# Ordering the ScalarE and VectorE evacuations of the joint matmul output in the first and second SAGE layers

A Trainium2 kernel in raw Bass, reviewed for correctness before it was run.

## The reference

~~~python
import numpy as np
import jax
import jax.numpy as jnp
def _softmax(x, axis=-1):
    return jax.nn.softmax(x, axis=axis)
def _gelu(x):
    return jax.nn.gelu(x, approximate=True)
def _silu(x):
    return jax.nn.silu(x)
def _sigmoid(x):
    return jax.nn.sigmoid(x)
def _layernorm(x, axis=-1, eps=1e-05):
    m = jnp.mean(x, axis=axis, keepdims=True)
    v = jnp.var(x, axis=axis, keepdims=True)
    return (x - m) / jnp.sqrt(v + eps)
def _scatter_add(tgt, idx, src, axis=0):
    return tgt.at[idx].add(src)
def _segment_sum(src, seg, n):
    return jax.ops.segment_sum(src, seg, n)
kernel_name = 'mk_gnn_preln_d4_gnn_r16_dd3f63'
def setup_inputs(seed: int=0):
    np.random.seed(seed)
    _w = jnp.asarray
    def _rec_inputs():
        import jax
        import jax.numpy as jnp
        _gk = jax.random.key(seed)
        x = -0.0001006 + 1 * jax.random.normal(jax.random.fold_in(_gk, 1), (3125, 96), jnp.float32)
        src = jax.random.randint(jax.random.fold_in(_gk, 2), (50000,), 0, 3125, jnp.int32)
        dst = jax.random.randint(jax.random.fold_in(_gk, 3), (50000,), 0, 3125, jnp.int32)
        _o = jnp.argsort(dst, stable=True)
        src = src[_o]
        dst = dst[_o]
        edge_weight = jax.random.uniform(jax.random.fold_in(_gk, 13), (50000,), jnp.float32, 0.0, 0.999999)
        return (x, src, dst, edge_weight)
    x, src, dst, edge_weight = _rec_inputs()
    def _L0_gnn_setup():
        import jax, jax.numpy as jnp
        import numpy as np
        N_NODES = 3125
        N_EDGES = 50000
        D_MODEL = 96
        HEADS = 4
        key = jax.random.key(seed)
        ks = jax.random.split(key, 6)
        scale = 1.0 / np.sqrt(D_MODEL)
        return {'embeds': jax.random.normal(ks[0], (N_NODES, D_MODEL), dtype=jnp.float32), 'qW': jax.random.normal(ks[1], (D_MODEL, D_MODEL), dtype=jnp.float32) * scale, 'kW': jax.random.normal(ks[2], (D_MODEL, D_MODEL), dtype=jnp.float32) * scale, 'vW': jax.random.normal(ks[3], (D_MODEL, D_MODEL), dtype=jnp.float32) * scale, 'rows': jax.random.randint(ks[4], (N_EDGES,), 0, N_NODES, dtype=jnp.int32), 'cols': jax.random.randint(ks[5], (N_EDGES,), 0, N_NODES, dtype=jnp.int32)}
    _L0_gnn_all = _L0_gnn_setup()
    _L0_gnn_in = {k: v for k, v in _L0_gnn_all.items() if k in ('qW', 'kW', 'vW')}
    del _L0_gnn_all
    def _L1_gnn_setup():
        import jax, jax.numpy as jnp
        import numpy as np
        N_NODES = 3125
        N_EDGES = 50000
        D_IN = 96
        D_HID = 96
        D_OUT = 96
        EPS = 1e-12
        def _sage_pool_layer(x, src, dst, Wp, bp, Ws, Wn, b, n_nodes):
            m = jax.nn.relu(x @ Wp + bp)
            msgs = m[src]
            agg = jax.ops.segment_max(msgs, dst, num_segments=n_nodes)
            agg = jnp.where(jnp.isfinite(agg), agg, 0.0)
            return x @ Ws + agg @ Wn + b
        def _l2norm(h):
            n = jnp.linalg.norm(h, axis=1, keepdims=True)
            return h / jnp.maximum(n, EPS)
        key = jax.random.key(seed)
        ks = jax.random.split(key, 16)
        x = jax.random.normal(ks[0], (N_NODES, D_IN), dtype=jnp.float32)
        src = jax.random.randint(ks[1], (N_EDGES,), 0, N_NODES)
        dst = jax.random.randint(ks[2], (N_EDGES,), 0, N_NODES)
        s = 1.0 / np.sqrt(D_IN)
        return {'x': x, 'src': src, 'dst': dst, 'Wp1': jax.random.normal(ks[3], (D_IN, D_IN), dtype=jnp.float32) * s, 'bp1': jnp.zeros((D_IN,), jnp.float32), 'Ws1': jax.random.normal(ks[4], (D_IN, D_HID), dtype=jnp.float32) * s, 'Wn1': jax.random.normal(ks[5], (D_IN, D_HID), dtype=jnp.float32) * s, 'b1': jnp.zeros((D_HID,), jnp.float32), 'Wp2': jax.random.normal(ks[6], (D_HID, D_HID), dtype=jnp.float32) * s, 'bp2': jnp.zeros((D_HID,), jnp.float32), 'Ws2': jax.random.normal(ks[7], (D_HID, D_OUT), dtype=jnp.float32) * s, 'Wn2': jax.random.normal(ks[8], (D_HID, D_OUT), dtype=jnp.float32) * s, 'b2': jnp.zeros((D_OUT,), jnp.float32)}
    _L1_gnn_all = _L1_gnn_setup()
    _L1_gnn_in = {k: v for k, v in _L1_gnn_all.items() if k in ('Wp1', 'bp1', 'Ws1', 'Wn1', 'b1', 'Wp2', 'bp2', 'Ws2', 'Wn2', 'b2')}
    del _L1_gnn_all
    def _L2_gnn_setup():
        import jax, jax.numpy as jnp
        import numpy as np
        N_NODES = 3125
        N_EDGES = 50000
        D = 96
        key = jax.random.key(seed)
        k1, k2, k3, k4, k5, k6 = jax.random.split(key, 6)
        x = jax.random.normal(k1, (N_NODES, D), dtype=jnp.float32)
        edge_row = jax.random.randint(k2, (N_EDGES,), 0, N_NODES, dtype=jnp.int32)
        edge_col = jax.random.randint(k3, (N_EDGES,), 0, N_NODES, dtype=jnp.int32)
        edge_val = jax.random.uniform(k4, (N_EDGES,), dtype=jnp.float32)
        stdv = 1.0 / np.sqrt(D)
        weight_G = jax.random.uniform(k5, (D, D), dtype=jnp.float32, minval=-stdv, maxval=stdv)
        bias_G = jax.random.uniform(k6, (D,), dtype=jnp.float32, minval=-stdv, maxval=stdv)
        return {'x': x, 'edge_row': edge_row, 'edge_col': edge_col, 'edge_val': edge_val, 'weight_G': weight_G, 'bias_G': bias_G}
    _L2_gnn_all = _L2_gnn_setup()
    _L2_gnn_in = {k: v for k, v in _L2_gnn_all.items() if k in ('weight_G', 'bias_G')}
    del _L2_gnn_all
    def _L3_gnn_setup():
        import jax, jax.numpy as jnp
        import numpy as np
        K = 16
        ALPHA = 0.1
        key = jax.random.key(seed)
        k1, k2 = jax.random.split(key)
        N, E, D = (3125, 50000, 96)
        x = jax.random.normal(k1, (N, D), dtype=jnp.float32)
        edge_index = jax.random.randint(k2, (2, E), 0, N, dtype=jnp.int64)
        return {'x': x, 'edge_index': edge_index}
    _L3_gnn_all = _L3_gnn_setup()
    _L3_gnn_in = {k: v for k, v in _L3_gnn_all.items() if k in ()}
    del _L3_gnn_all
    return {'x': x, 'src': src, 'dst': dst, 'edge_weight': edge_weight, 'L0_gnn_qW': _L0_gnn_in['qW'], 'L0_gnn_kW': _L0_gnn_in['kW'], 'L0_gnn_vW': _L0_gnn_in['vW'], 'L1_gnn_Wp1': _L1_gnn_in['Wp1'], 'L1_gnn_bp1': _L1_gnn_in['bp1'], 'L1_gnn_Ws1': _L1_gnn_in['Ws1'], 'L1_gnn_Wn1': _L1_gnn_in['Wn1'], 'L1_gnn_b1': _L1_gnn_in['b1'], 'L1_gnn_Wp2': _L1_gnn_in['Wp2'], 'L1_gnn_bp2': _L1_gnn_in['bp2'], 'L1_gnn_Ws2': _L1_gnn_in['Ws2'], 'L1_gnn_Wn2': _L1_gnn_in['Wn2'], 'L1_gnn_b2': _L1_gnn_in['b2'], 'L2_gnn_weight_G': _L2_gnn_in['weight_G'], 'L2_gnn_bias_G': _L2_gnn_in['bias_G']}
def reference(x, src, dst, edge_weight, L0_gnn_qW, L0_gnn_kW, L0_gnn_vW, L1_gnn_Wp1, L1_gnn_bp1, L1_gnn_Ws1, L1_gnn_Wn1, L1_gnn_b1, L1_gnn_Wp2, L1_gnn_bp2, L1_gnn_Ws2, L1_gnn_Wn2, L1_gnn_b2, L2_gnn_weight_G, L2_gnn_bias_G):
    import jax
    import jax.numpy as jnp
    def _L0_gnn_ref(embeds, qW, kW, vW, rows, cols):
        import jax, jax.numpy as jnp
        import numpy as np
        N_NODES = 3125
        N_EDGES = 50000
        D_MODEL = 96
        HEADS = 4
        nvar, d = embeds.shape
        dh = d // HEADS
        e = rows.shape[0]
        q = (embeds[rows] @ qW).reshape(e, HEADS, dh)
        k = (embeds[cols] @ kW).reshape(e, HEADS, dh)
        v = (embeds[cols] @ vW).reshape(e, HEADS, dh)
        scores = jnp.clip(jnp.einsum('ehd,ehd->eh', q, k), -10.0, 10.0)
        exp_s = jnp.exp(scores)
        norms = jax.ops.segment_sum(exp_s, rows, num_segments=nvar)[rows]
        w = exp_s / (norms + 1e-08)
        res = jax.ops.segment_sum(w[:, :, None] * v, rows, num_segments=nvar).reshape(nvar, d)
        return embeds + res
    def _L1_gnn_ref(x, src, dst, Wp1, bp1, Ws1, Wn1, b1, Wp2, bp2, Ws2, Wn2, b2):
        import jax, jax.numpy as jnp
        import numpy as np
        N_NODES = 3125
        N_EDGES = 50000
        D_IN = 96
        D_HID = 96
        D_OUT = 96
        EPS = 1e-12
        def _sage_pool_layer(x, src, dst, Wp, bp, Ws, Wn, b, n_nodes):
            m = jax.nn.relu(x @ Wp + bp)
            msgs = m[src]
            agg = jax.ops.segment_max(msgs, dst, num_segments=n_nodes)
            agg = jnp.where(jnp.isfinite(agg), agg, 0.0)
            return x @ Ws + agg @ Wn + b
        def _l2norm(h):
            n = jnp.linalg.norm(h, axis=1, keepdims=True)
            return h / jnp.maximum(n, EPS)
        n = x.shape[0]
        h = _sage_pool_layer(x, src, dst, Wp1, bp1, Ws1, Wn1, b1, n)
        h = jax.nn.relu(h)
        h = _l2norm(h)
        h = _sage_pool_layer(h, src, dst, Wp2, bp2, Ws2, Wn2, b2, n)
        h = _l2norm(h)
        return h
    def _L2_gnn_ref(x, edge_row, edge_col, edge_val, weight_G, bias_G):
        import jax, jax.numpy as jnp
        import numpy as np
        N_NODES = 3125
        N_EDGES = 50000
        D = 96
        support = x @ weight_G
        gathered = support[edge_col] * edge_val[:, None]
        out = jax.ops.segment_sum(gathered, edge_row, num_segments=x.shape[0])
        return out + bias_G
    def _L3_gnn_ref(x, edge_index):
        import jax, jax.numpy as jnp
        import numpy as np
        K = 16
        ALPHA = 0.1
        N = x.shape[0]
        loop = jnp.arange(N, dtype=edge_index.dtype)
        row = jnp.concatenate([edge_index[0], loop])
        col = jnp.concatenate([edge_index[1], loop])
        deg = jax.ops.segment_sum(jnp.ones_like(col, dtype=x.dtype), col, num_segments=N)
        deg_inv_sqrt = jnp.where(deg > 0, jax.lax.rsqrt(jnp.maximum(deg, 1e-30)), 0.0)
        norm = (deg_inv_sqrt[row] * deg_inv_sqrt[col])[:, None]
        h = x
        for _ in range(K):
            h_neighbors = jax.ops.segment_sum(norm * h[row], col, num_segments=N)
            h = (1.0 - ALPHA) * h_neighbors + ALPHA * x
        return h
    edge_index = jnp.stack([src, dst])
    h = jnp.maximum(_layernorm(x, axis=-1), 0.0)
    x = x + _L0_gnn_ref(h, L0_gnn_qW, L0_gnn_kW, L0_gnn_vW, src, dst)
    h = jnp.maximum(_layernorm(x, axis=-1), 0.0)
    x = x + _L1_gnn_ref(h, src, dst, L1_gnn_Wp1, L1_gnn_bp1, L1_gnn_Ws1, L1_gnn_Wn1, L1_gnn_b1, L1_gnn_Wp2, L1_gnn_bp2, L1_gnn_Ws2, L1_gnn_Wn2, L1_gnn_b2)
    h = jnp.maximum(_layernorm(x, axis=-1), 0.0)
    x = x + _L2_gnn_ref(h, src, dst, edge_weight, L2_gnn_weight_G, L2_gnn_bias_G)
    h = jnp.maximum(_layernorm(x, axis=-1), 0.0)
    x = x + _L3_gnn_ref(h, edge_index)
    return x
_drawn_inputs = setup_inputs
def setup_inputs(seed=0):
    import zlib
    import numpy as np
    out = dict(_drawn_inputs(seed))
    spreads = {'L1_gnn_bp1': (0.0, 0.1),
     'L1_gnn_b1': (0.0, 0.1),
     'L1_gnn_bp2': (0.0, 0.1),
     'L1_gnn_b2': (0.0, 0.1)}
    factors = {}
    for name, (base, spread) in spreads.items():
        noise = np.random.default_rng([zlib.crc32(name.encode()), seed]).standard_normal(out[name].shape)
        drawn = base * np.exp(spread * noise) if base else spread * noise
        out[name] = jnp.asarray(drawn.astype(out[name].dtype))
    for name, factor in factors.items():
        out[name] = (out[name] * factor).astype(out[name].dtype)
    return out
~~~

## The kernel before

This version failed with a data race:

~~~text
PsumBankConflict: PSUM bank conflict (core 0): Activation READ(l1_out0) and the earlier DVE READ(l1_out0) both use PSUM bank 2, partitions 0-31, and nothing orders them: the earlier instruction is DVE instruction #1497 and engine Activation is only synchronized with DVE instructions through #1494. Two engines may not access one 2048-byte PSUM bank within the same 32-partition quadrant at the same time, reads included and whether or not their bytes overlap (here partitions 0-127 on DVE and 0-127 on Activation): the bank is one single-ported RAM per partition and the hardware does not arbitrate. On trn2 the NEFF runs to completion and NRT reports TRAINIUM_NC_ERROR_TYPE_PSUM_COLLISION (NRT_EXEC_COMPLETED_WITH_ERR, code 1004), a colliding read can return corrupted data and a colliding Activation or DVE write is mostly dropped; measured for every pairing of a PE write, an Activation read or write and a DVE read or write in one block, clean across quadrants and across banks. Order the two with a semaphore wait, or put them on different banks. (neuron-cc's scheduler fences such pairs, in a pass concourse does not run; Tile serializes the accesses to each PSUM bank.)
Prior Instruction I-17229 : DVE TensorCopy wait:S[l1_multiplied]>=1 out=[dt.float32@l1_out_set+96:[[1920, 128], [1, 96]]] in=[dt.float32@l1_out0_set+96:[[512, 128], [1, 96]]]  update:S[l1_own_kept]++1
[cut]
~~~

Parts that the change does not touch are left out, as marked.

~~~python
import math
from contextlib import ExitStack
import concourse.bass as bass
from concourse import mybir
F32 = mybir.dt.float32
F16 = mybir.dt.float16
I32 = mybir.dt.int32
ALU = mybir.AluOpType
ACT = mybir.ActivationFunctionType
AX = mybir.AxisListType
N = 3125
E = 50000
D = 96
HEADS = 4
DH = D // HEADS
VW = 32
P = 128
T = -(-N // P)
NP = T * P
LAST = N - (T - 1) * P
BLK = 4 * P
RING = 4
LOOPS = -(-E // (BLK * RING))
NBLK = LOOPS * RING
EP = NBLK * BLK
CHUNKS = EP // P
LAST_BLOCKS = -(-E // BLK) - (LOOPS - 1) * RING
PAD_DST = 4000
EXT = EP + 2 * BLK
NB = -(-E // BLK)
ZERO_ROW = NB * BLK
GROUP = 16
NGROUP = NP // GROUP
KEYS = GROUP * T
WIN = 3
PHASES = 4
WROWS = CHUNKS * PHASES
NSTEP = NGROUP * WIN
GT = -(-NGROUP // P)
USED = -(-E // P)
STEPS = (USED + NGROUP - 1) | 1
STILES = -(-STEPS // P)
SPAD = STILES * P
W_SCALE = 1024.0
K_PROP = 16
ALPHA = 0.1
GSCALE = 4096.0
# ... lines 48 to 65 left out
def make_constants(nc, ctx):
    c = Consts()
    c.gather_sem = lambda name: ctx.enter_context(nc.semaphore(name))
    sb = lambda name, shape, dt: ctx.enter_context(nc.sbuf_tensor(name, shape, dt))
# ... lines 70 to 74 left out
    with (
        nc.semaphore("const_step") as const_step,
        nc.sbuf_tensor("iota_i", [P, KEYS], I32) as iota_i,
# ... lines 78 to 92 left out
def layernorm_relu(nc, name, x, h, sq):
    with stack() as ctx:
        mean, var = (ctx.enter_context(nc.sbuf_tensor(f"{name}_{n}", [P, T], F32)) for n in ("mean", "var"))
        sem = lambda n: ctx.enter_context(nc.semaphore(f"{name}_{n}"))
# ... lines 97 to 119 left out
GROUPS = ((0, 5), (5, 5), (10, 5), (15, 5), (20, 3), (23, 2))
PAIRS = [(t, min(2, T - t)) for t in range(0, T, 2)]
# ... lines 122 to 127 left out
def first_layer(nc, c, res_dram, xh_dram, x_dram, Wp, bp, Ws, b, table, self_dram, upper, lists):
    RINGS, OUTS = 4, 6
    with stack() as ctx:
        sb = lambda n, shape, dt: ctx.enter_context(nc.sbuf_tensor(f"l1_{n}", shape, dt))
        sem = lambda n: ctx.enter_context(nc.semaphore(f"l1_{n}"))
# ... lines 133 to 139 left out
        turn_ps = [ctx.enter_context(nc.psum_tensor(f"l1_turn{i}", [P, 512], F32)) for i in range(2)]
        out_ps = [ctx.enter_context(nc.psum_tensor(f"l1_out{i}", [P, 512], F32)) for i in range(OUTS)]
        loaded = [sem(f"loaded{g}") for g in range(len(GROUPS))]
        stored = [sem(f"stored{i}") for i in range(2)]
        w_loaded, x_stored, listed, ones_made, eps_made, d_step, x_ready, measured, std_ready, scaled = (
            sem("w_loaded"), sem("x_stored"), sem("listed"), sem("ones_made"), sem("eps_made"), sem("step"), sem("x_ready"), sem("measured"),
            sem("std_ready"), sem("scaled"))
        h_made, turned, copied, multiplied, pooled, own_kept = (
            sem("h_made"), sem("turned"), sem("copied"), sem("multiplied"), sem("pooled"), sem("own_kept"))
        block = ctx.enter_context(nc.Block())
        group_of = [g for g, (_, m) in enumerate(GROUPS) for _ in range(m)]
        place = lambda t: out[:, group_of[t] % 2, t - GROUPS[group_of[t]][0], :, :]
        @block.sync
        def _(sp):
            for g, (t, m) in enumerate(GROUPS):
                sp.dma_start(raw[:, t:t + m, :, :].rearrange("p t h f -> p t (h f)"), res_dram[:, t:t + m, :]).then_inc(loaded[g], 16)
                sp.dma_start(x[:, t:t + m, :], node_view(xh_dram)[:, t:t + m, :]).then_inc(loaded[g], 16)
            for tile, dram in lists:
                sp.dma_start(tile, dram).then_inc(listed, 16)
            for g, (t, m) in enumerate(GROUPS):
                sp.wait_ge(x_ready, g + 1)
                sp.dma_start(node_view(x_dram)[:, t:t + m, :], x[:, t:t + m, :]).then_inc(x_stored, 16)
                sp.wait_ge(pooled, t + m)
                sp.dma_start(node_view(table)[:, t:t + m, :], out[:, g % 2, 0:m, 0, :]).then_inc(stored[g % 2], 16)
                sp.wait_ge(own_kept, t + m)
                sp.dma_start(node_view(self_dram)[:, t:t + m, :], out[:, g % 2, 0:m, 1, :]).then_inc(stored[g % 2], 16)
            sp.wait_ge(x_stored, 16 * len(GROUPS))
            sp.wait_ge(listed, 16 * len(lists))
            for i in range(2):
                sp.wait_ge(stored[i], 32 * len(GROUPS[i::2]))
        @block.gpsimd
        def _(pool):
            nc.gpsimd.memset(hT[D:D + 1, :, :], 1.0).then_inc(ones_made, 1)
            pool.wait_ge(ones_made, 1)
            nc.gpsimd.affine_select(out=upper[:, :], in_=c.ones[:, :], compare_op=ALU.is_ge, fill=0.0,
                                    base=0, pattern=[[1, P]], channel_multiplier=-1)
        @block.tensor
        def _(pe):
            def turn(t):
                pe.wait_ge(h_made, t + 1)
                if t >= 2:
                    pe.wait_ge(copied, t - 1)
                nc.tensor.transpose(turn_ps[t % 2][0:D, 0:P], h[:, t % RINGS, :], c.ident[:, :]).then_inc(turned, 1)
            def multiply(t):
                pe.wait_ge(copied, t + 1)
                if t >= OUTS:
                    pe.wait_ge(pooled, t - OUTS + 1)
                    pe.wait_ge(own_kept, t - OUTS + 1)
                nc.tensor.matmul(out_ps[t % OUTS][:, 0:2 * D], hT[:, t % RINGS, :], w[:, :], start=True, stop=True).then_inc(multiplied, 1)
            turn(0)
            pe.wait_ge(w_loaded, 64)
            pe.wait_ge(ones_made, 1)
            for t in range(T):
                if t + 1 < T:
                    turn(t + 1)
                multiply(t)
        @block.scalar
        def _(act):
            def root(g):
                t, m = GROUPS[g]
                act.wait_ge(measured, g + 1)
                nc.scalar.activation(std[:, t:t + m], mean_var[:, t:t + m, 1], ACT.Sqrt, bias=eps[:, 0:1]).then_inc(std_ready, 1)
            def normalise(t):
                act.wait_ge(scaled, group_of[t] + 1)
                if t >= RINGS:
                    act.wait_ge(turned, t - RINGS + 1)
                nc.scalar.activation(h[:, t % RINGS, :], x[:, t, :], ACT.Relu, bias=shift[:, t:t + 1], scale=scale[:, t:t + 1]).then_inc(h_made, 1)
            def copy(t):
                act.wait_ge(turned, t + 1)
                if t >= RINGS:
                    act.wait_ge(multiplied, t - RINGS + 1)
                nc.scalar.activation(hT[0:D, t % RINGS, :], turn_ps[t % 2][0:D, 0:P], ACT.Copy).then_inc(copied, 1)
            def pool_rows(t):
                act.wait_ge(multiplied, t + 1)
                g = group_of[t]
                if g >= 2:
                    act.wait_ge(stored[g % 2], 32 * (g // 2))
                nc.scalar.activation(place(t)[:, 0, :], out_ps[t % OUTS][:, 0:D], ACT.Relu).then_inc(pooled, 1)
            load_joint_weights(act, w, Wp, Ws, bp, b, w_loaded)
            act.wait_ge(eps_made, 1)
            root(0)
            for s in range(T + 3):
                if s < T:
                    normalise(s)
                    g = group_of[s]
                    if s == GROUPS[g][0] + 1 and g + 1 < len(GROUPS):
                        root(g + 1)
                if 1 <= s <= T:
                    copy(s - 1)
                if s >= 3:
                    pool_rows(s - 3)
        @block.vector
        def _(dve):
            done = [0]
            def then_wait(ins):
                done[0] += 1
                ins.then_inc(d_step, 1)
                dve.wait_ge(d_step, done[0])
            def sum_up(g):
                t, m = GROUPS[g]
                tiles = slice(t, t + m)
                dve.wait_ge(loaded[g], 32)
                then_wait(nc.vector.tensor_scalar(inv[:, tiles, :], raw[:, tiles, :, DH], 1e-8, None, ALU.add))
                then_wait(nc.vector.reciprocal(inv[:, tiles, :], inv[:, tiles, :]))
                then_wait(nc.vector.tensor_tensor(term[:, 0:m, :].rearrange("p t (h f) -> p t h f", h=HEADS), raw[:, tiles, :, 0:DH],
                                                  inv[:, tiles, :].unsqueeze(3).to_broadcast([P, m, HEADS, DH]), ALU.mult))
                nc.vector.tensor_tensor(x[:, tiles, :], x[:, tiles, :], term[:, 0:m, :], ALU.add).then_inc(x_ready, 1)
                dve.wait_ge(x_ready, g + 1)
                for i in range(m):
                    last = nc.vector.bn_stats(stats[:, t + i, :], x[:, t + i, :])
                then_wait(last)
                for i in range(m):
                    last = nc.vector.bn_aggr(mean_var[:, t + i, :], stats[:, t + i, :])
                last.then_inc(measured, 1)
            def scale_up(g):
                t, m = GROUPS[g]
                tiles = slice(t, t + m)
                dve.wait_ge(std_ready, g + 1)
                then_wait(nc.vector.reciprocal(scale[:, tiles], std[:, tiles]))
                nc.vector.scalar_tensor_tensor(shift[:, tiles], mean_var[:, tiles, 0], -1.0, scale[:, tiles], ALU.mult, ALU.mult).then_inc(scaled, 1)
            def keep_own(g):
                t, m = GROUPS[g]
                if g >= 2:
                    dve.wait_ge(stored[g % 2], 32 * (g // 2))
                for i in range(m):
                    dve.wait_ge(multiplied, t + i + 1)
                    nc.vector.tensor_copy(place(t + i)[:, 1, :], out_ps[(t + i) % OUTS][:, D:2 * D]).then_inc(own_kept, 1)
            nc.vector.memset(eps[:, :], 1e-5).then_inc(eps_made, 1)
            for g in range(len(GROUPS)):
                sum_up(g)
                scale_up(g)
                if g >= 1:
                    keep_own(g - 1)
            keep_own(len(GROUPS) - 1)
def second_layer(nc, c, rows_dram, self_dram, Wn, Wp, bp, Ws, b, table, lists):
    RINGS = 4
    with stack() as ctx:
        sb = lambda n, shape, dt: ctx.enter_context(nc.sbuf_tensor(f"l2_{n}", shape, dt))
        sem = lambda n: ctx.enter_context(nc.semaphore(f"l2_{n}"))
        agg, own = sb("agg", [P, T, D], F32), sb("own", [P, T, D], F32)
        aggT, rows, square, o, oT = (sb("aggT", [D, RINGS, P], F32), sb("rows", [P, RINGS, D], F32), sb("square", [P, 2, D], F32),
                                     sb("o", [P, RINGS, D], F32), sb("oT", [D + 1, RINGS, P], F32))
        sums, norm = sb("sums", [P, T], F32), sb("norm", [P, T], F32)
        wn, w = sb("wn", [D, D], F32), sb("w", [D + 1, 2 * D], F32)
        out = sb("out", [P, 2, 5, 2, D], F32)
        ps = lambda n: [ctx.enter_context(nc.psum_tensor(f"l2_{n}{i}", [P, 512], F32)) for i in range(2)]
        agg_ps, sum_ps, o_ps, out_ps = ps("agg_ps"), ps("sum_ps"), ps("o_ps"), ps("out_ps")
        picked = [c.gather_sem(f"l2_picked{p}") for p in range(len(PAIRS))]
        own_loaded = [sem(f"own_loaded{g}") for g in range(len(GROUPS))]
        stored = [sem(f"stored{i}") for i in range(2)]
        wn_loaded, w_loaded, listed, ones_made = sem("wn_loaded"), sem("w_loaded"), sem("listed"), sem("ones_made")
        agg_turned, agg_copied, summed, added, squared, rooted, n_step, o_made, o_turned, o_copied, multiplied, pooled, own_kept = (
            sem("agg_turned"), sem("agg_copied"), sem("summed"), sem("added"), sem("squared"), sem("rooted"), sem("n_step"), sem("o_made"),
            sem("o_turned"), sem("o_copied"), sem("multiplied"), sem("pooled"), sem("own_kept"))
        block = ctx.enter_context(nc.Block())
        group_of = [g for g, (_, m) in enumerate(GROUPS) for _ in range(m)]
        place = lambda t: out[:, group_of[t] % 2, t - GROUPS[group_of[t]][0], :, :]
        TURN_O, MULTIPLY = 5, 6
        LAST_STEP = T + MULTIPLY
        pair_ending = {t + m - 1: p for p, (t, m) in enumerate(PAIRS)}
        @block.gpsimd
        def _(pool):
            for p, (t, m) in enumerate(PAIRS):
                for i in range(m):
                    nc.gpsimd.indirect_dma_start(agg[:, t + i, :], None, rows_dram,
                                                 bass.IndirectOffsetOnAxis(ap=c.end_row[:, t + i:t + i + 1], axis=0)).then_inc(picked[p], 16)
            nc.gpsimd.memset(oT[D:D + 1, :, :], 1.0).then_inc(ones_made, 1)
            for p, (t, m) in enumerate(PAIRS):
                pool.wait_ge(picked[p], 16 * m)
        @block.sync
        def _(sp):
            sp.dma_start(wn[:, :], Wn).then_inc(wn_loaded, 16)
            for g, (t, m) in enumerate(GROUPS):
                sp.dma_start(own[:, t:t + m, :], node_view(self_dram)[:, t:t + m, :]).then_inc(own_loaded[g], 16)
            load_joint_weights(sp, w, Wp, Ws, bp, b, w_loaded)
            for tile, dram in lists:
                sp.dma_start(tile, dram).then_inc(listed, 16)
            for g in range(len(GROUPS)):
                sp.wait_ge(own_loaded[g], 16)
            for g, (t, m) in enumerate(GROUPS):
                sp.wait_ge(pooled, t + m)
                sp.dma_start(node_view(table)[:, t:t + m, :], out[:, g % 2, 0:m, 0, :]).then_inc(stored[g % 2], 16)
                sp.wait_ge(own_kept, t + m)
                sp.dma_start(node_view(self_dram)[:, t:t + m, :], out[:, g % 2, 0:m, 1, :]).then_inc(stored[g % 2], 16)
            sp.wait_ge(listed, 16 * len(lists))
            for i in range(2):
                sp.wait_ge(stored[i], 32 * len(GROUPS[i::2]))
        @block.tensor
        def _(pe):
            def turn_agg(t):
                pe.wait_ge(picked[t // 2], 16 * PAIRS[t // 2][1])
                if t >= 2:
                    pe.wait_ge(agg_copied, t - 1)
                nc.tensor.transpose(agg_ps[t % 2][0:D, 0:P], agg[:, t, :], c.ident[:, :]).then_inc(agg_turned, 1)
            def sum_agg(t):
                pe.wait_ge(agg_copied, t + 1)
                if t >= 2:
                    pe.wait_ge(added, t - 1)
                nc.tensor.matmul(sum_ps[t % 2][:, 0:D], aggT[:, t % RINGS, :], wn[:, :], start=True, stop=True).then_inc(summed, 1)
            def turn_o(t):
                pe.wait_ge(o_made, t + 1)
                if t >= 2:
                    pe.wait_ge(o_copied, t - 1)
                nc.tensor.transpose(o_ps[t % 2][0:D, 0:P], o[:, t % RINGS, :], c.ident[:, :]).then_inc(o_turned, 1)
            def multiply(t):
                pe.wait_ge(o_copied, t + 1)
                if t >= 2:
                    pe.wait_ge(pooled, t - 1)
                    pe.wait_ge(own_kept, t - 1)
                nc.tensor.matmul(out_ps[t % 2][:, 0:2 * D], oT[:, t % RINGS, :], w[:, :], start=True, stop=True).then_inc(multiplied, 1)
            pe.wait_ge(wn_loaded, 16)
            for s in range(LAST_STEP):
                if s == MULTIPLY:
                    pe.wait_ge(w_loaded, 64)
                    pe.wait_ge(ones_made, 1)
                if s >= MULTIPLY:
                    multiply(s - MULTIPLY)
                if 0 <= s - TURN_O < T:
                    turn_o(s - TURN_O)
                if 0 <= s - 1 < T:
                    sum_agg(s - 1)
                if s < T:
                    turn_agg(s)
        @block.scalar
        def _(act):
            def copy_agg(t):
                act.wait_ge(agg_turned, t + 1)
                if t >= RINGS:
                    act.wait_ge(summed, t - RINGS + 1)
                nc.scalar.activation(aggT[:, t % RINGS, :], agg_ps[t % 2][0:D, 0:P], ACT.Copy).then_inc(agg_copied, 1)
            def root(p):
                t, m = PAIRS[p]
                act.wait_ge(squared, t + m)
                nc.scalar.activation(norm[:, t:t + m], sums[:, t:t + m], ACT.Sqrt).then_inc(rooted, 1)
            def copy_o(t):
                act.wait_ge(o_turned, t + 1)
                if t >= RINGS:
                    act.wait_ge(multiplied, t - RINGS + 1)
                nc.scalar.activation(oT[0:D, t % RINGS, :], o_ps[t % 2][0:D, 0:P], ACT.Copy).then_inc(o_copied, 1)
            def pool_rows(t):
                act.wait_ge(multiplied, t + 1)
                g = group_of[t]
                if g >= 2:
                    act.wait_ge(stored[g % 2], 32 * (g // 2))
                nc.scalar.activation(place(t)[:, 0, :], out_ps[t % 2][:, 0:D], ACT.Relu).then_inc(pooled, 1)
            for s in range(LAST_STEP):
                if s >= MULTIPLY:
                    pool_rows(s - MULTIPLY)
                if 0 <= s - TURN_O < T:
                    copy_o(s - TURN_O)
                if s - 1 in pair_ending:
                    root(pair_ending[s - 1])
                if s < T:
                    copy_agg(s)
        @block.vector
        def _(dve):
            done = [0]
            def then_wait(ins):
                done[0] += 1
                ins.then_inc(n_step, 1)
                dve.wait_ge(n_step, done[0])
            def add(t):
                g = group_of[t]
                if t == GROUPS[g][0]:
                    dve.wait_ge(own_loaded[g], 16)
                dve.wait_ge(summed, t + 1)
                nc.vector.tensor_tensor(rows[:, t % RINGS, :], sum_ps[t % 2][:, 0:D], own[:, t, :], ALU.add).then_inc(added, 1)
                dve.wait_ge(added, t + 1)
                nc.vector.scalar_tensor_tensor(square[:, t % 2, :], rows[:, t % RINGS, :], 0.0, rows[:, t % RINGS, :], ALU.max, ALU.mult,
                                               accum_out=sums[:, t:t + 1]).then_inc(squared, 1)
            def scale(p):
                t, m = PAIRS[p]
                dve.wait_ge(rooted, p + 1)
                then_wait(nc.vector.tensor_scalar(norm[:, t:t + m], norm[:, t:t + m], 1e-12, None, ALU.max))
                then_wait(nc.vector.reciprocal(norm[:, t:t + m], norm[:, t:t + m]))
                for i in range(m):
                    if t + i >= RINGS:
                        dve.wait_ge(o_turned, t + i - RINGS + 1)
                    nc.vector.tensor_scalar(o[:, (t + i) % RINGS, :], rows[:, (t + i) % RINGS, :], 0.0, norm[:, t + i:t + i + 1],
                                            ALU.max, ALU.mult).then_inc(o_made, 1)
            def keep_own(t):
                g = group_of[t]
                if g >= 2:
                    dve.wait_ge(stored[g % 2], 32 * (g // 2))
                dve.wait_ge(multiplied, t + 1)
                nc.vector.tensor_copy(place(t)[:, 1, :], out_ps[t % 2][:, D:2 * D]).then_inc(own_kept, 1)
            for s in range(LAST_STEP):
                if s >= MULTIPLY:
                    keep_own(s - MULTIPLY)
                if 0 <= s - 1 < T:
                    add(s - 1)
                if s - 1 in pair_ending:
                    scale(pair_ending[s - 1])
def third_layer(nc, c, rows_dram, self_dram, x_dram, x, Wn, G, parts, place):
    RINGS = 4
    with stack() as ctx:
        sb = lambda n, shape, dt: ctx.enter_context(nc.sbuf_tensor(f"l3_{n}", shape, dt))
        sem = lambda n: ctx.enter_context(nc.semaphore(f"l3_{n}"))
        agg = place[:, :, :, :].rearrange("p t a d -> p (t a d)").bitcast(F32).rearrange("p (t d) -> p t d", d=D)
        own = sb("own", [P, T, D], F32)
        aggT, rows, square, h, hT = (sb("aggT", [D, RINGS, P], F32), sb("rows", [P, RINGS, D], F32), sb("square", [P, 2, D], F32),
                                     sb("h", [P, RINGS, D], F32), sb("hT", [D, RINGS, P], F32))
        sums, norm = sb("sums", [P, T], F32), sb("norm", [P, T], F32)
        stats, mean_var = sb("stats", [P, T, 6], F32), sb("mean_var", [P, T, 2], F32)
        std, scale, shift, eps = sb("std", [P, T], F32), sb("scale", [P, T], F32), sb("shift", [P, T], F32), sb("eps", [P, 1], F32)
        wn, wg = sb("wn", [D, D], F32), sb("wg", [D, D], F32)
        ps = lambda n: [ctx.enter_context(nc.psum_tensor(f"l3_{n}{i}", [P, 512], F32)) for i in range(2)]
        agg_ps, sum_ps, h_ps, out_ps = ps("agg_ps"), ps("sum_ps"), ps("h_ps"), ps("out_ps")
        picked = [c.gather_sem(f"l3_picked{p}") for p in range(len(PAIRS))]
        own_loaded, x_loaded = ([sem(f"{n}_loaded{g}") for g in range(len(GROUPS))] for n in ("own", "x"))
        wn_loaded, wg_loaded, eps_made = sem("wn_loaded"), sem("wg_loaded"), sem("eps_made")
        agg_turned, agg_copied, summed, added, squared, rooted, n_step, x_ready, measured, std_ready, scaled = (
            sem("agg_turned"), sem("agg_copied"), sem("summed"), sem("added"), sem("squared"), sem("rooted"), sem("n_step"), sem("x_ready"),
            sem("measured"), sem("std_ready"), sem("scaled"))
        h_made, h_turned, h_copied, multiplied, hi_kept, lo_kept = (
            sem("h_made"), sem("h_turned"), sem("h_copied"), sem("multiplied"), sem("hi_kept"), sem("lo_kept"))
        block = ctx.enter_context(nc.Block())
        group_of = [g for g, (_, m) in enumerate(GROUPS) for _ in range(m)]
        TURN_H, MULTIPLY = 5, 6
        LAST_STEP = T + MULTIPLY + 1
        pair_ending = {t + m - 1: p for p, (t, m) in enumerate(PAIRS)}
        @block.gpsimd
        def _(pool):
            for p, (t, m) in enumerate(PAIRS):
                for i in range(m):
                    nc.gpsimd.indirect_dma_start(agg[:, t + i, :], None, rows_dram,
                                                 bass.IndirectOffsetOnAxis(ap=c.end_row[:, t + i:t + i + 1], axis=0)).then_inc(picked[p], 16)
            for p, (t, m) in enumerate(PAIRS):
                pool.wait_ge(picked[p], 16 * m)
        @block.sync
        def _(sp):
            sp.dma_start(wn[:, :], Wn).then_inc(wn_loaded, 16)
            for g, (t, m) in enumerate(GROUPS):
                sp.dma_start(own[:, t:t + m, :], node_view(self_dram)[:, t:t + m, :]).then_inc(own_loaded[g], 16)
# ... lines 474 to 476 left out
        def _(pe):
# ... lines 478 to 492 left out
            def multiply(t):
                pe.wait_ge(h_copied, t + 1)
                if t >= 2:
                    pe.wait_ge(lo_kept, t - 1)
                nc.tensor.matmul(out_ps[t % 2][:, 0:D], hT[:, t % RINGS, :], wg[:, :], start=True, stop=True).then_inc(multiplied, 1)
            pe.wait_ge(wn_loaded, 16)
            for s in range(LAST_STEP):
                if s == MULTIPLY:
                    pe.wait_ge(wg_loaded, 16)
                if 0 <= s - MULTIPLY < T:
                    multiply(s - MULTIPLY)
                if 0 <= s - TURN_H < T:
                    turn_h(s - TURN_H)
# ... lines 506 to 510 left out
        def _(act):
# ... lines 512 to 531 left out
            def copy_h(t):
                act.wait_ge(h_turned, t + 1)
                if t >= RINGS:
                    act.wait_ge(multiplied, t - RINGS + 1)
                nc.scalar.activation(hT[:, t % RINGS, :], h_ps[t % 2][0:D, 0:P], ACT.Copy).then_inc(h_copied, 1)
            def keep_high(t):
                act.wait_ge(multiplied, t + 1)
                nc.scalar.activation(parts[:, t, 0, :], out_ps[t % 2][:, 0:D], ACT.Copy, scale=ROW_SCALE).then_inc(hi_kept, 1)
            act.wait_ge(eps_made, 1)
            for s in range(LAST_STEP + 1):
                if 0 <= s - MULTIPLY < T:
                    keep_high(s - MULTIPLY)
                if 0 <= s - TURN_H < T:
                    copy_h(s - TURN_H)
# ... lines 546 to 554 left out
        def _(dve):
# ... lines 556 to 595 left out
            nc.vector.memset(eps[:, :], 1e-5).then_inc(eps_made, 1)
            for s in range(LAST_STEP + 1):
                if 0 <= s - MULTIPLY < T:
                    keep_low(s - MULTIPLY)
                if 0 <= s - 1 < T:
                    add(s - 1)
# ... lines 602 to 605 left out
def attention_inputs(nc, c, x_dram, qW, kW, vW, xh_dram, q_dram, k_dram, v_dram):
    with stack() as ctx:
        sb = lambda name, shape, dt: ctx.enter_context(nc.sbuf_tensor(name, shape, dt))
# ... lines 609 to 622 left out
        with (
            nc.semaphore("x_loaded") as x_loaded,
            nc.semaphore("pad_zeroed") as pad_zeroed,
            nc.semaphore("w_copied") as w_copied,
            nc.semaphore("row_made") as row_made,
# ... lines 628 to 659 left out
        tr_ps = [ctx.enter_context(nc.psum_tensor(f"a_tr{i}", [P, 512], F32)) for i in range(2)]
        q_ps, k_ps, v_ps = ([ctx.enter_context(nc.psum_tensor(f"a_{n}{i}", [P, 512], F32)) for i in range(2)] for n in "qkv")
        sem = lambda name: ctx.enter_context(nc.semaphore(name))
# ... lines 663 to 732 left out
def edge_lists(nc, c, src, dst, weight, src_pad, dst_pad, dst_ext, w_pad, src_cols, dst_cols, w_cols, same_dram, win_dram, first_row):
    npad = EP + P - E
    quarter = CHUNKS // 4
    with stack() as ctx:
        sb = lambda name, shape, dt: ctx.enter_context(nc.sbuf_tensor(name, shape, dt))
# ... lines 738 to 743 left out
        rows_ps = [ctx.enter_context(nc.psum_tensor(f"rows_ps{i}", [P, 512], F32)) for i in range(3)]
        sem = lambda name: ctx.enter_context(nc.semaphore(name))
# ... lines 746 to 808 left out
def adjacency_windows(nc, c, win_dram, first_row, tables, tables_dram, overflow):
    with stack() as ctx:
        sb = lambda name, shape, dt: ctx.enter_context(nc.sbuf_tensor("win_" + name, shape, dt))
# ... lines 812 to 822 left out
        first_ps = ctx.enter_context(nc.psum_tensor("win_first_ps", [P, PHASES, 512], F32))
        over_ps = ctx.enter_context(nc.psum_tensor("win_over_ps", [P, 512], F32))
        more_ps = [ctx.enter_context(nc.psum_tensor(f"win_more_ps{u}", [P, 512], F32)) for u in range(2)]
        turned_ps = [first_ps[:, n, :] for n in range(4)] + [ps[:, :] for ps in more_ps]
        sem = lambda name: ctx.enter_context(nc.semaphore("win_" + name))
# ... lines 828 to 909 left out
def build_adjacency(nc, c, adj, tables):
    RINGS = 4
    with stack() as ctx:
        sb = lambda name, shape, dt: ctx.enter_context(nc.sbuf_tensor(name, shape, dt))
        lane_hot, key_hot = sb("lane_hot", [P, RINGS, WIN, P], F16), sb("key_hot", [P, RINGS, WIN, KEYS], F16)
        count_ps = [ctx.enter_context(nc.psum_tensor(f"count{i}", [P, 512], F32)) for i in range(2)]
        sem = lambda name: ctx.enter_context(nc.semaphore(name))
# ... lines 917 to 958 left out
def walk_adjacency(nc, c, adj, overflow, src_pad, dst_pad, group_dram):
# ... lines 960 to 962 left out
    with stack() as ctx:
        sb = lambda name, shape, dt: ctx.enter_context(nc.sbuf_tensor("walk_" + name, shape, dt))
# ... lines 965 to 980 left out
        ps = [ctx.enter_context(nc.psum_tensor(f"walk_ps{i}", [P, 512], F32)) for i in range(6)]
        part_ps = [ctx.enter_context(nc.psum_tensor(f"walk_part{i}", [P, 512], F32)) for i in range(2)]
        sem = lambda name: ctx.enter_context(nc.semaphore("walk_" + name))
# ... lines 984 to 1114 left out
def attention(nc, c, adj, q_dram, k_dram, v_dram, res_dram):
    S_RINGS, E_PAIRS = 4, 3
    AHEAD, MASK_AHEAD = 6, 2
    TILES = T * T
    PAIRS = -(-TILES // 2)
# ... lines 1120 to 1122 left out
    with stack() as ctx:
        sb = lambda name, shape, dt: ctx.enter_context(nc.sbuf_tensor(name, shape, dt))
# ... lines 1125 to 1131 left out
        s_ps = [ctx.enter_context(nc.psum_tensor(f"s_ps{i}", [P, 512], F32)) for i in range(S_RINGS)]
        a_ps = [ctx.enter_context(nc.psum_tensor(f"a_ps{i}", [P, 1024], F16)) for i in range(2)]
        o_ps = [ctx.enter_context(nc.psum_tensor(f"o_ps{i}", [P, 512], F32)) for i in range(2)]
        turned_at = slice(256, 256 + HEADS * VW)
        sem = lambda name: ctx.enter_context(nc.semaphore(name))
# ... lines 1137 to 1259 left out
QUARTER = 4
HALF = QUARTER * GROUP
PIECES = (7, 6, 6, 6)
def pass_tables(tables_dram, part):
    return tables_dram.rearrange("p n (t q s) -> p n t q s", t=T, q=2)[:, :, :, part, :]
def max_pass(nc, c, name, table_dram, src_rows, same_all, tables, rows_dram, weights_dram, part, count=None):
    SAME, LEAD = 4, 4
    PARTS = T * QUARTER
    assert RING == QUARTER and HALF * 2 == P and sum(PIECES) == T and NB <= PARTS <= P
    with stack() as ctx:
        sb = lambda n, shape, dt: ctx.enter_context(nc.sbuf_tensor(f"{name}_{n}", shape, dt))
        ps = lambda n: ctx.enter_context(nc.psum_tensor(f"{name}_{n}", [P, 512], F32))
        sem = lambda n: ctx.enter_context(nc.semaphore(f"{name}_{n}"))
# ... lines 1273 to 1289 left out
        piece_ps = ctx.enter_context(nc.psum_tensor(f"{name}_piece", [P, 1024], F16))
# ... lines 1291 to 1499 left out
ROW_SCALE = 64.0
PASSES = (12, 9, 4)
def weighted_layer(nc, c, adj, parts, weights_dram, x, bias_dram, g, norm):
    SLOTS, STATES = 6, 2
    mean_var, scale, shift, scale_base, shift_base, coef, root = norm
    with stack() as ctx:
        sb = lambda n, shape, dt: ctx.enter_context(nc.sbuf_tensor(f"ws_{n}", shape, dt))
        sem = lambda n: ctx.enter_context(nc.semaphore(f"ws_{n}"))
# ... lines 1508 to 1512 left out
        banks = [ctx.enter_context(nc.psum_tensor(f"ws_sums{i}", [P, 512], F32)) for i in range(8)]
# ... lines 1514 to 1629 left out
SUM_SCALE = 1024.0
def sum_pass(nc, c, overflow, table_dram, src_cols, dst_cols, w_cols, place, parts, x):
    banks = [(n, min(512, NP - n)) for n in range(0, NP, 512)]
    with stack() as ctx:
        sb = lambda n, shape, dt: ctx.enter_context(nc.sbuf_tensor(f"sum_{n}", shape, dt))
        sem = lambda n: ctx.enter_context(nc.semaphore(f"sum_{n}"))
# ... lines 1636 to 1649 left out
        sums_ps = [ctx.enter_context(nc.psum_tensor(f"sums{n}", [P, 512], F32)) for n in range(len(banks))]
        back_ps = ctx.enter_context(nc.psum_tensor("sums_back", [P, 512], F32))
# ... lines 1652 to 1749 left out
def propagate(nc, c, adj, x, g0, norm, out):
    BANKS, SIDE, STATES, BASES = 5, 3, 4, 4
    PART = 5
    mean_var, scale, shift, scale_base, shift_base, coef, root = norm
    with stack() as ctx:
        ps = [ctx.enter_context(nc.psum_tensor(f"prop{i}", [P, 512], F32)) for i in range(BANKS)]
        sb = lambda n, shape, dt: ctx.enter_context(nc.sbuf_tensor(n, shape, dt))
# ... lines 1757 to 1761 left out
        sem = lambda n: ctx.enter_context(nc.semaphore(n))
# ... lines 1763 to 1823 left out
def gnn(nc, x, src, dst, edge_weight, qW, kW, vW, Wp1, bp1, Ws1, Wn1, b1, Wp2, bp2, Ws2, Wn2, b2, G, bG, out):
    scratch = lambda name, shape, dt=F32: nc.dram_tensor(name, shape, dt).ap()
# ... lines 1826 to 1839 left out
    with stack() as ctx:
        c = make_constants(nc, ctx)
        attention_inputs(nc, c, x, qW, kW, vW, xh_dram, q_dram, k_dram, v_dram)
        adj = ctx.enter_context(nc.sbuf_tensor("adj", [P, T, NP], F16))
        overflow = ctx.enter_context(nc.sbuf_tensor("overflow", [1, 1], I32))
        with stack() as own:
            first_row = own.enter_context(nc.sbuf_tensor("first_row", [1, PHASES, CHUNKS], F32))
            edge_lists(nc, c, src, dst, edge_weight, src_pad, dst_pad, dst_ext, w_pad, src_cols, dst_cols, w_cols, same_dram, win_dram, first_row)
            tables = own.enter_context(nc.sbuf_tensor("tables", [P, 4, NSTEP], F32))
# ... lines 1849 to 1852 left out
        c.deg = ctx.enter_context(nc.sbuf_tensor("deg", [P, T], F32))
        c.end_row = ctx.enter_context(nc.sbuf_tensor("end_row", [P, T], I32))
        passes = ctx.enter_context(stack())
        src_rows = passes.enter_context(nc.sbuf_tensor("max_src_rows", [P, CHUNKS], I32))
        same_all = passes.enter_context(nc.sbuf_tensor("max_same_all", [NB, BLK], F16))
        tables = passes.enter_context(nc.sbuf_tensor("max_tables", [P, 4, T, QUARTER * WIN], F32))
        table_lists = lambda part: [(tables[:, n, :, :], pass_tables(tables_dram, part)[:, n, :, :]) for n in range(4)]
        self_dram = scratch("self_dram", (P, T * D))
        upper = passes.enter_context(nc.sbuf_tensor("upper", [P, P], F32))
# ... lines 1862 to 1869 left out
        with stack() as own:
            xt = own.enter_context(nc.sbuf_tensor("x_nodes", [P, T, D], F32))
            norm = [own.enter_context(nc.sbuf_tensor("mean_var", [P, T, 2], F32))] + [
                own.enter_context(nc.sbuf_tensor(n, [P, T], F32)) for n in ("scale", "shift", "scale_base", "shift_base", "coef", "root")]
            g0 = own.enter_context(nc.sbuf_tensor("g0", [P, T, 2, D], F16))
            with stack() as sums:
                support = sums.enter_context(nc.sbuf_tensor("support_parts", [P, T, 2, D], F16))
# ... lines 1877 to 1881 left out
_INS = ["x", "src", "dst", "edge_weight", "L0_gnn_qW", "L0_gnn_kW", "L0_gnn_vW", "L1_gnn_Wp1", "L1_gnn_bp1", "L1_gnn_Ws1",
        "L1_gnn_Wn1", "L1_gnn_b1", "L1_gnn_Wp2", "L1_gnn_bp2", "L1_gnn_Ws2", "L1_gnn_Wn2", "L1_gnn_b2",
        "L2_gnn_weight_G", "L2_gnn_bias_G"]
def kernel(**inputs):
# ... lines 1886 to 1890 left out
    for name in _INS:
        a = np.ascontiguousarray(inputs[name])
        arrays[f"in_{name}_dram"] = a
        args.append(nc.dram_tensor(f"in_{name}_dram", a.shape, mybir.dt.from_np(a.dtype), kind="ExternalInput").ap())
    out = nc.dram_tensor("out_0_dram", (N, D), F32, kind="ExternalOutput").ap()
# ... lines 1896 to 1899 left out
~~~

## The change

Each output bank holds two halves of one joint matmul: ScalarE takes the pooled half through Relu, and VectorE copies the node's own half. The change puts the two reads of a bank in sequence by making VectorE's copy wait for ScalarE's `pooled` count instead of the matmul's. TensorE then needs only `own_kept` before it reuses a bank, since that count implies the other. In the second layer VectorE's copy also moves one step later, so that it does not stall on the ScalarE work of the same step.

~~~diff
--- before.py
+++ after.py
@@ -182,9 +182,8 @@
                 nc.tensor.transpose(turn_ps[t % 2][0:D, 0:P], h[:, t % RINGS, :], c.ident[:, :]).then_inc(turned, 1)
             def multiply(t):
                 pe.wait_ge(copied, t + 1)
                 if t >= OUTS:
-                    pe.wait_ge(pooled, t - OUTS + 1)
                     pe.wait_ge(own_kept, t - OUTS + 1)
                 nc.tensor.matmul(out_ps[t % OUTS][:, 0:2 * D], hT[:, t % RINGS, :], w[:, :], start=True, stop=True).then_inc(multiplied, 1)
             turn(0)
             pe.wait_ge(w_loaded, 64)
@@ -261,9 +260,9 @@
                 t, m = GROUPS[g]
                 if g >= 2:
                     dve.wait_ge(stored[g % 2], 32 * (g // 2))
                 for i in range(m):
-                    dve.wait_ge(multiplied, t + i + 1)
+                    dve.wait_ge(pooled, t + i + 1)
                     nc.vector.tensor_copy(place(t + i)[:, 1, :], out_ps[(t + i) % OUTS][:, D:2 * D]).then_inc(own_kept, 1)
             nc.vector.memset(eps[:, :], 1e-5).then_inc(eps_made, 1)
             for g in range(len(GROUPS)):
                 sum_up(g)
@@ -343,9 +342,8 @@
                 nc.tensor.transpose(o_ps[t % 2][0:D, 0:P], o[:, t % RINGS, :], c.ident[:, :]).then_inc(o_turned, 1)
             def multiply(t):
                 pe.wait_ge(o_copied, t + 1)
                 if t >= 2:
-                    pe.wait_ge(pooled, t - 1)
                     pe.wait_ge(own_kept, t - 1)
                 nc.tensor.matmul(out_ps[t % 2][:, 0:2 * D], oT[:, t % RINGS, :], w[:, :], start=True, stop=True).then_inc(multiplied, 1)
             pe.wait_ge(wn_loaded, 16)
             for s in range(LAST_STEP):
@@ -420,13 +418,13 @@
             def keep_own(t):
                 g = group_of[t]
                 if g >= 2:
                     dve.wait_ge(stored[g % 2], 32 * (g // 2))
-                dve.wait_ge(multiplied, t + 1)
+                dve.wait_ge(pooled, t + 1)
                 nc.vector.tensor_copy(place(t)[:, 1, :], out_ps[t % 2][:, D:2 * D]).then_inc(own_kept, 1)
-            for s in range(LAST_STEP):
-                if s >= MULTIPLY:
-                    keep_own(s - MULTIPLY)
+            for s in range(LAST_STEP + 1):
+                if s - 1 >= MULTIPLY:
+                    keep_own(s - 1 - MULTIPLY)
                 if 0 <= s - 1 < T:
                     add(s - 1)
                 if s - 1 in pair_ending:
                     scale(pair_ending[s - 1])
~~~

## The check

The check is the build for the chip, then a run in the instruction-level simulator with its race detector on. The run must end, and the outputs must be finite and agree with the reference within bounds. The ways it can end:

A. it passes
B. a data race: two accesses to the same memory (SBUF, PSUM or DRAM) that nothing orders, a PSUM bank conflict among them
C. a semaphore race: a wait that different increments can meet, or an increment or clear that is not ordered with a wait and can change what the wait sees
D. deadlock or hang: instructions wait on each other for ever, whether the build finds the cycle, the simulator stops, or the run times out
E. NaN or inf turns up in an output or on the way
F. wrong values: finite, but they differ from the reference by more than the check allows
G. a read of memory that was never written or still holds another tile's data, or an access out of bounds
H. the build refuses the kernel: no space, an operand or instruction that the hardware rules do not allow, or a check of the builder such as low-precision accumulation
I. the chip stops the program with an error

## The review, before the run

**Bank order in both layers.** The PSUM page of the Trainium skill says that two engines may not access one bank and quadrant at once, reads included. The chain is now PE `multiplied`, then ACT `pool_rows`, then `pooled`, then DVE `tensor_copy`, then `own_kept`, then PE again. Dropping `pe.wait_ge(pooled, ...)` is sound, because `own_kept` >= n implies `pooled` >= n. Dropping DVE's wait on `multiplied` is sound for the same reason. The reported conflict on `l1_out0` is closed.

**First-layer schedule: the place that deserves the least trust.** `pooled` arrives later in ACT's program than the matmul did, and DVE works by whole groups.

- DVE's order is `sum_up(0) scale_up(0) sum_up(1) scale_up(1) keep_own(0) sum_up(2) ...`.
- `keep_own(0)` covers tiles 0 to 4 and now needs `pooled` to reach 5.
- ACT's step s is `normalise(s)`, then possibly `root(g + 1)`, then `copy(s - 1)`, then `pool_rows(s - 3)`.
- The root is taken when `s == GROUPS[g][0] + 1`: root(1) at s=1 and root(2) at s=6.

Tracing ACT:
- At s=1, root(1) needs `measured` >= 2, which `sum_up(1)` gives before any `keep_own`. This is fine.
- At s=5, `normalise(5)` needs `scaled` >= 2, given by `scale_up(1)`. Then `copy(4)` and `pool_rows(2)` run, so `pooled` is 3.
- At s=6, `normalise(6)` passes. Then root(2) executes `act.wait_ge(measured, g + 1)` with g=2 and needs 3. The third increment is the end of `sum_up(2)`.

Tracing DVE:
- It enters `keep_own(0)` and copies tiles 0, 1 and 2.
- At i=3 it executes `dve.wait_ge(pooled, t + i + 1)` and needs 4. The fourth increment comes from `pool_rows(3)`, at the end of ACT's step 6, behind root(2).
- `sum_up(2)` stands behind this `keep_own(0)`.

ACT therefore waits for DVE's `sum_up(2)`, while DVE waits for ACT's `pool_rows(3)`. No other engine can raise either count. PE stops at `multiply(5)`, which needs `copied` >= 6 from `copy(5)`, also behind root(2). SP stops at `pooled` >= 5.

The old wait on `multiplied` did not close this cycle. `multiply(4)` needs only `copy(4)` at s=5, ahead of root(2).

**Races before that point.** Tiles 0 to 2 use separate banks out0 to out2, and each DVE read follows ACT's read. `turn_ps` reuse waits on `copied`. `h` and `hT` rings wait on `turned` and `multiplied`. The two halves of `place(t)` are disjoint SBUF bytes. Nothing here should be reported first.

**Second layer.** The loop now runs s = 0..31 with T=25 and LAST_STEP=31, and `keep_own(s - 7)` covers tiles 0 to 24 exactly once.
- DVE step s needs `pool_rows(s - 7)`, done in ACT step s-1.
- PE's `multiply(t)` at step t+6 needs `keep_own(t - 2)`, at DVE step t+5.
- `scale` in DVE step s needs ACT's root in step s. That follows `pool_rows(s - 6)` and `multiply(s - 6)`, which needs `keep_own(s - 8)` at DVE step s-1. No cycle.
- `stored` waits refer to a group two back, whose DMAs need counts reached several steps earlier.

Only the second layer received the step shift. The first layer's group loop kept its order.

**Shapes, numerics, build.** Operands, dtypes and arithmetic are unchanged. PSUM use is still 2 + 6 banks in layer one and 8 in layer two.

**Chances.** A 3%, B 3%, C 1%, D 91%, E 0%, F 1%, G 0%, H 1%, I 0%.

Forecast: D

## The result

The version deadlocked.

~~~text
DeadlockException: Deadlock detected!
simulate(): machine quiescent with 22 timeline(s) still parked — deadlock:
  core 0 I-16744: parked on SemWait { wait: SyncWait { sync_type: semaphore, id: 197, ant_name: Some("l1_pooled"), wait_mode: sem_ge_imm, wait_value: Some(5), wait_reg: None }, receive_overhead_ns: 0 }
  core 0 I-16820: parked on DeviceAcquire { device: Engine { engine: PE, component: WAIT_STAGE }, role: OTHER, parts: DeviceParts { mask: 65535, mode: 0 } }
  core 0 I-16820: parked on SemWait { wait: SyncWait { sync_type: semaphore, id: 195, ant_name: Some("l1_copied"), wait_mode: sem_ge_imm, wait_value: Some(6), wait_reg: None }, receive_overhead_ns: 29 }
  core 0 I-16822: parked on DeviceAcquire { device: Engine { engine: PE, component: WAIT_STAGE }, role: OTHER, parts: DeviceParts { mask: 65535, mode: 0 } }
  core 0 I-16978: parked on SemWait { wait: SyncWait { sync_type: semaphore, id: 190, ant_name: Some("l1_measured"), wait_mode: sem_ge_imm, wait_value: Some(3), wait_reg: None }, receive_overhead_ns: 8 }
  core 0 I-16980: parked on DeviceAcquire { device: Engine { engine: Activation, component: WAIT_STAGE }, role: OTHER, parts: DeviceParts { mask: 65535, mode: 0 } }
  core 0 I-17216: parked on SemWait { wait: SyncWait { sync_type: semaphore, id: 197, ant_name: Some("l1_pooled"), wait_mode: sem_ge_imm, wait_value: Some(4), wait_reg: None }, receive_overhead_ns: 7 }
  core 0 I-17218: parked on DeviceAcquire { device: Engine { engine: DVE, component: WAIT_STAGE }, role: OTHER, parts: DeviceParts { mask: 65535, mode: 0 } }
  core 0 I-17220: parked on DeviceAcquire { device: Engine { engine: DVE, component: WAIT_STAGE }, role: OTHER, parts: DeviceParts { mask: 65535, mode: 0 } }
  core 0 I-17222: parked on DeviceAcquire { device: Engine { engine: DVE, component: WAIT_STAGE }, role: OTHER, parts: DeviceParts { mask: 65535, mode: 0 } }
  core 0 I-17224: parked on DeviceAcquire { device: Engine { engine: DVE, component: WAIT_STAGE }, role: OTHER, parts: DeviceParts { mask: 65535, mode: 0 } }
  core 0 I-17226: parked on DeviceAcquire { device: Engine { engine: DVE, component: WAIT_STAGE }, role: OTHER, parts: DeviceParts { mask: 65535, mode: 0 } }
  core 0 I-17228: parked on DeviceAcquire { device: Engine { engine: DVE, component: WAIT_STAGE }, role: OTHER, parts: DeviceParts { mask: 65535, mode: 0 } }
  core 0 I-17229: parked on DeviceAcquire { device: Engine { engine: DVE, component: WAIT_STAGE }, role: OTHER, parts: DeviceParts { mask: 65535, mode: 0 } }
[cut]
~~~

## The repair

A later version passed the same check. Against the failing version:

~~~diff
--- before.py
+++ after.py
@@ -261,21 +261,22 @@
                 if g >= 2:
                     dve.wait_ge(stored[g % 2], 32 * (g // 2))
                 for i in range(m):
                     dve.wait_ge(pooled, t + i + 1)
                     nc.vector.tensor_copy(place(t + i)[:, 1, :], out_ps[(t + i) % OUTS][:, D:2 * D]).then_inc(own_kept, 1)
             nc.vector.memset(eps[:, :], 1e-5).then_inc(eps_made, 1)
             for g in range(len(GROUPS)):
                 sum_up(g)
                 scale_up(g)
-                if g >= 1:
-                    keep_own(g - 1)
-            keep_own(len(GROUPS) - 1)
+                if g >= 2:
+                    keep_own(g - 2)
+            for g in range(len(GROUPS) - 2, len(GROUPS)):
+                keep_own(g)
 def second_layer(nc, c, rows_dram, self_dram, Wn, Wp, bp, Ws, b, table, lists):
     RINGS = 4
     with stack() as ctx:
         sb = lambda n, shape, dt: ctx.enter_context(nc.sbuf_tensor(f"l2_{n}", shape, dt))
         sem = lambda n: ctx.enter_context(nc.semaphore(f"l2_{n}"))
         agg, own = sb("agg", [P, T, D], F32), sb("own", [P, T, D], F32)
         aggT, rows, square, o, oT = (sb("aggT", [D, RINGS, P], F32), sb("rows", [P, RINGS, D], F32), sb("square", [P, 2, D], F32),
                                      sb("o", [P, RINGS, D], F32), sb("oT", [D + 1, RINGS, P], F32))
         sums, norm = sb("sums", [P, T], F32), sb("norm", [P, T], F32)
~~~

## Why

**Code order on the two engines.** On ScalarE, step s runs `normalise(s)`, then the root if one falls due, then `copy(s - 1)`, then `pool_rows(s - 3)`. The condition `if s == GROUPS[g][0] + 1 and g + 1 < len(GROUPS):` puts `root(2)` at s=6, because group 1 starts at tile 5. So `pool_rows(2)`, at s=5, stands before `root(2)`, and `pool_rows(3)`, at the end of s=6, stands behind it.

On VectorE the loop gives `sum_up(0)`, `scale_up(0)`, `sum_up(1)`, `scale_up(1)`, `keep_own(0)`, `sum_up(2)`. So `keep_own(0)`, which copies tiles 0 to 4, stands before `sum_up(2)`.

**The cycle.** `sum_up(2)` gives the third `measured` increment, and `root(2)` waits for it through `act.wait_ge(measured, g + 1)` with g=2. The changed line `dve.wait_ge(pooled, t + i + 1)` asks for 4 at i=3, and that increment comes from `pool_rows(3)`. `pooled` stands at 3. ScalarE waits for an instruction behind VectorE's wait, and VectorE waits for one behind ScalarE's.

The report shows exactly these values: `l1_measured` parked at `wait_value: Some(3)` and `l1_pooled` parked at `Some(4)`. The other two semaphore waits in the printed part follow from the cycle. `l1_copied` at 6 is TensorE's `multiply(5)`, since `copy(5)` lies behind `root(2)`. `l1_pooled` at 5 is the store queue at the end of group 0.

The earlier wait on `multiplied` needed only 5 for this group. `multiply(4)` depends on work that ScalarE finishes by s=5, so the earlier version had no such cycle, but it let the two engines read one bank unordered.

**The general form.** `root(g + 2)` falls at step `GROUPS[g + 1][0] + 1`. The last two tiles of group g are pooled at that step, after the root, and at the next step. Any `keep_own(g)` placed before `sum_up(g + 2)` would lock, for g = 0 to 3.

**The repair.** `if g >= 2:` with `keep_own(g - 2)` moves the copies of each group g from 0 to 3 behind `sum_up(g + 2)` and `scale_up(g + 2)`. `measured` then reaches 3 before VectorE asks for any `pooled` value, `root(2)` passes, and `pool_rows(3)` and `pool_rows(4)` run. The loop over the last two groups is needed so that every tile is still copied.

The later copies do not starve the banks. When ScalarE reaches `root(3)` at s=11 it has needed `multiply(7)`, for `pool_rows(7)` at s=10, which waits for `own_kept` 2. `keep_own(0)`, which stands before `sum_up(3)` on VectorE, gives 5. Likewise `root(5)` at s=21 needs `multiply(17)` and `own_kept` 12, against 15 given by the copies that stand before `sum_up(5)`.

This is a cure, not a silencing. The wait on `pooled` that closes the bank conflict stays in place, and only the order of VectorE's work changes.

**Lines with no part in it.** The removal of `pe.wait_ge(pooled, ...)` in both layers and the one-step shift in the second layer are untouched by the repair. The failing run stopped before the second layer, but the repaired version passed with those lines as they are.

**What is not settled.** The report is cut: 14 of the 22 parked timelines are printed and the other 8 are not visible. A smaller reordering, for instance one that places `keep_own(g - 2)` between `sum_up(g)` and `scale_up(g)`, was not run.

## On a chip

The same hang is to be expected on a chip, ending in an execution timeout: the two engines' waits can never be satisfied, whatever the timing. This rests on the code and on the Trainium skill's page "Debugging Trainium Hangs", which names an unsatisfiable set of semaphore waits as a cause of hangs; the kernel was not run on a chip.

## The review in hindsight

The review was right, and its parked counts match the report: `measured` 3, `pooled` 4, `copied` 6, and the store queue at `pooled` 5. The deciding step was to write out ScalarE's order inside step 6 and VectorE's group order, and to see that `pool_rows(3)` lies "behind root(2)" while "`sum_up(2)` stands behind this `keep_own(0)`". Its second-layer conclusion also held, since those lines passed unchanged in the repaired version.

One point is left implicit. "`multiply(4)` needs only `copy(4)` at s=5" does not mention TensorE's own order, in which `turn(t + 1)` precedes `multiply(t)`. `turn(5)` also needs `normalise(5)` from step 5, which comes before `copy(4)` in that step and so before `root(2)`; the review's statement stands.

## What to carry to other kernels

When a wait is moved from one engine's count to a later engine's count, find where the new increment stands in that engine's program, and list every wait in front of it. If any of those waits needs work that stands behind the moved wait, the kernel deadlocks. Check this most carefully where one engine works by groups and the other by tiles with lookahead, because the lookahead can demand a later group before the current one is finished. When the same ordering fix goes into two pipelines, trace each schedule separately.
